# A change to a kernel

A Trainium2 kernel in raw Bass. Each change is traced through the code before it is run; then its result is given, and at the end why.

## The kernel

This version passes the check below. Parts that the changes do not touch are left out, as marked.

~~~python
from contextlib import ExitStack
import concourse.bass as bass
from concourse import mybir
F32 = mybir.dt.float32
F32R = mybir.dt.float32r
BF16 = mybir.dt.bfloat16
U32 = mybir.dt.uint32
I32 = mybir.dt.int32
ALU = mybir.AluOpType
ACT = mybir.ActivationFunctionType
AX = mybir.AxisListType
P = 128
D = 512
# ... lines 14 to 19 left out
XSCALE = float(32) ** -0.5
# ... lines 21 to 29 left out
NBLK = 15
NSH = 16
NDIR = 8
# ... lines 33 to 98 left out
def units_in_order():
    order = []
    for n in range(NCH - 2, NSLOT):
        for kind, slot in enumerate((up_slot, down_slot)):
# ... lines 103 to 140 left out
def build(nc, x, ctx, tails, wq, bq, wk, bk, wv, bv, wo, bo, ak, av, aq, ap_, abp, rw, rb,
          w1, b1, w2, b2, out):
    st = ExitStack()
    with st:
        def sb(name, shape, dt=F32):
            return st.enter_context(nc.sbuf_tensor(name, shape, dt))
        bank = [st.enter_context(nc.psum_tensor(f"bank{i}", [P, 512], F32)) for i in range(2)]
        sc = st.enter_context(nc.psum_tensor("sc", [P, 4, 512], F32))
        bank += [sc[:, i, :] for i in range(4)]
        bank += [st.enter_context(nc.psum_tensor(f"bank{i}", [P, 512], F32)) for i in range(6, 8)]
# ... lines 151 to 215 left out
        tab = sb("tab", [P, NBLK, 3])
# ... lines 217 to 229 left out
        def sb1(name, shape, dt=F32):
            return part1.enter_context(nc.sbuf_tensor(name, shape, dt))
# ... lines 232 to 270 left out
        ring1 = sb("ring1", [P, 2048])
        hr = sb("hr", [P, 2, D])
        wsh2, wsl2 = sb("wsh2", [P, 2048], F32R), sb("wsl2", [P, 2048], F32R)
        ring4 = sb("ring4", [P, 2048])
        xBh = sb("xBh", [P, 4, 256], F32R)
        wsh1 = sb("wsh1", [P, 2048], F32R)
        ring2 = sb("ring2", [P, 2048])
        wsl1 = sb("wsl1", [P, 2048], F32R)
        xBl = sb("xBl", [P, 4, 256], F32R)
        ring3 = sb("ring3", [P, 2048])
        xr = sb("xr", [P, 2, D])
        ring0, ring5 = sb("ring0", [P, 2048]), sb("ring5", [P, 2048])
        hh = sb("hh", [P, 4, D], F32R)
        hl = sb("hl", [P, 4, D], F32R)
        ring6, ring7 = sb("ring6", [P, 2048]), sb("ring7", [P, 2048])
        GT = sb("GT", [P, 1, D], F32R)
        iota512 = sb("iota512", [P, D])
        ring = [ring0, ring1, ring2, ring3, ring4, ring5, ring6, ring7]
        wsh, wsl = [wsh0, wsh1, wsh2], [wsl0, wsl1, wsl2]
        xh, xl = (xAh, xBh), (xAl, xBl)
        hg = hr
        hTh = hh[:, :, :].rearrange("p a (b k) -> p (a b) k", b=4)
# ... lines 293 to 298 stand in the diff
        second = (sm, xa, bot, bpt)
        xrows = nc.dram_tensor("xrows", (4 * P, D), F32, kind="Internal").ap()
        ktail = nc.dram_tensor("ktail", (P, NB * 4 * TAIL), F32, kind="Internal").ap()
        vtail = nc.dram_tensor("vtail", (NB, TAIL, D), F32, kind="Internal").ap()
        table = nc.dram_tensor("table", (NBLK * P, 3), F32, kind="Internal").ap()
        yrows = nc.dram_tensor("yrows", (2 * 4 * P + NBLK * P, D), F32, kind="Internal").ap()
        names = (
            "wo_in aq_in ap_in bk_in small_in ctx_in kt_out vt_out kt_in vt_in rows_in zero_in table_in tab_in even_in odd_in even_out odd_out yz_in y_in out_in "
# ... lines 307 to 316 stand in the diff
        bank_read = [st.enter_context(nc.semaphore(f"bank{i}_read")) for i in (0, 1, 7)]
        wk_in = [st.enter_context(nc.semaphore(f"wk{c}_in")) for c in range(4)]
        tails_in = [st.enter_context(nc.semaphore(f"tails{c}_in")) for c in range(4)]
        wv_in = [st.enter_context(nc.semaphore(f"wv{c}_in")) for c in range(2)]
        wq_in = [st.enter_context(nc.semaphore(f"wq{c}_in")) for c in range(2)]
        x_in = [st.enter_context(nc.semaphore(f"x{h}_in")) for h in range(2)]
        ring_in = [st.enter_context(nc.semaphore(f"ring{i}_in")) for i in range(NR)]
        b1_in = [st.enter_context(nc.semaphore(f"b1_{k}_in")) for k in range(2)]
        pj = [bank[0], bank[1], bank[7]]
        uses = projections()
        use = {u: n for n, u in enumerate(uses)}
        pob = bank[6]
        three = ((0, 0), (0, 1), (1, 0))
        def pj_of(*what):
            return pj[use[what] % 3]
        def read_of(*what):
            return bank_read[use[what] % 3]
        def reads_up_to(u):
            return sum(uses[m][0] != "up" for m in range(u % 3, u + 1, 3))
        def wait_read(e, *what):
            e.wait_ge(read_of(*what), reads_up_to(use[what]))
        def last_use(b_):
            return max(u for u in range(len(uses)) if u % 3 == b_)
        def up_bank(s_):
            return pj_of("up", s_) if s_ < 2 else bank[2 + s_ % 2]
# ... lines 342 to 353 left out
        def key_bank(h, g):
            return bank[g if h else 4 + g]
# ... lines 356 to 390 left out
        def sync(e):
# ... lines 392 to 397 left out
            for src, dst, landed in ((wv, wvt, wv_in), (x, xres, x_in), (wq, wqt, wq_in)):
                for h in range(2):
                    c = slice(2 * h, 2 * h + 2)
# ... lines 401 to 444 left out
            for n in range(NCH):
# ... lines 446 to 457 left out
                if n == 3:
                    e.wait_ge(s["zero_dve"], 2)
# ... lines 460 to 480 left out
            def wait_slot(n):
                m = n - NR
                if m < 32:
                    e.wait_ge(s["wl_dve"], m + 1)
                else:
# ... lines 486 to 489 left out
                    else:
                        e.wait_ge(s["wl_dve"], 32 + 4 * k + q + 1)
# ... lines 492 to 529 left out
            for t in range(4):
                if t < 3:
                    e.wait_ge(s["sum_dve"], t + 1)
                else:
                    e.wait_ge(s["sum_act"], 1)
                e.dma_start(out[t], xres[:, t, :]).then_inc(s["out_in"], 16)
            e.wait_ge(s["out_in"], 64)
        def pool(e):
# ... lines 538 to 566 left out
            def context_lo(i, j):
# ... lines 568 to 572 left out
                e.tensor_tensor(block_lo(i, j), block_raw(i, j), block_hi(i, j).bitcast(F32),
                                ALU.subtract).then_inc(s["cl_pool"], 1)
            def weight_sums(kind, w, n):
# ... lines 576 to 578 left out
                if n == 0:
                    for landed in (wk_in, wv_in)[kind]:
                        e.wait_ge(landed, 16)
                    e.tensor_tensor(out, weight_raw(w, 0, 1), weight_raw(w, 0, 0), ALU.subtract).then_inc(s["wsum_pool"], 1)
                elif n == 1:
                    e.wait_ge(s["wsum_pool"], count)
                    e.tensor_tensor(out, weight_raw(w, 1, 1), sums_[:, 4, :, :], ALU.subtract).then_inc(s["wsum_pool"], 1)
                elif n == 2:
                    e.tensor_tensor(out, weight_raw(w, 1, 1), weight_raw(w, 0, 1), ALU.subtract).then_inc(s["wsum_pool"], 1)
                else:
# ... lines 589 to 593 left out
                    e.tensor_tensor(out, weight_raw(w, 1, 0), sums_[:, 5, :, :], ALU.subtract).then_inc(s["wsum_pool"], 1)
            def weight_lo(kind, hi, lo, n):
# ... lines 596 to 599 left out
                e.tensor_tensor(lo[:, p_, :, :], (wks, wvs)[kind][:, p_, :, :], hi[:, p_, :, :].bitcast(F32),
                                ALU.subtract).then_inc(s["wsl_pool"], 1)
# ... lines 602 to 618 left out
            def rows(l, t):
# ... lines 620 to 622 left out
                e.tensor_scalar(xa[:], xres[:, t, :], mv[:, t, 0:1], rstd[:, t:t + 1], ALU.subtract,
                                ALU.mult).then_inc(s["xa_pool"], 1)
            def attention_scaled(t):
                e.wait_ge(s["nrm_dve"], t + 1)
                e.tensor_tensor(smv, smv, rs[:].unsqueeze(2).to_broadcast([P, 8, 64]), ALU.mult).then_inc(s["nm_pool"], 1)
            def split_lo(t):
                c = slice(P * (t % 2), P * (t % 2) + P)
                e.wait_ge(s["xh_act"], t + 1)
                e.tensor_tensor(xl[t // 2][:, :, c], xaT[:], xh[t // 2][:, :, c].bitcast(F32),
                                ALU.subtract).then_inc(s["xl_pool"], 1)
            def output_weights_lo(t, what):
                e.wait_ge(s["woh_act"], 2 * t + what + 1)
                e.tensor_tensor(wol[:], wqt[:], woh[:].bitcast(F32), ALU.subtract).then_inc(s["wol_pool"], 1)
            def query_weights_lo(h):
                c = slice(2 * h, 2 * h + 2)
                e.wait_ge(s["wqh_act"], h + 1)
                e.tensor_tensor(wol[:, c, :], wqt[:, c, :], woh[:, c, :].bitcast(F32),
                                ALU.subtract).then_inc(s["wql_pool"], 1)
# ... lines 641 to 690 left out
            e.dma_start(tab[:], table.rearrange("(k p) c -> p k c", p=P)).then_inc(s["tab_in"], 16)
# ... lines 692 to 706 left out
            def store(k):
                e.wait_ge(s["yh_act"], k + 1)
                if k == 0:
                    e.wait_ge(s["yz_in"], 16)
                e.indirect_dma_start(yrows, bass.IndirectOffsetOnAxis(ap=tabi[:, 1, k:k + 1], axis=0), yr[:, k % 2, :],
# ... lines 712 to 714 left out
            for k in range(NDIR):
# ... lines 716 to 719 left out
            e.wait_ge(s["even_out"], 16 * ((NDIR + 1) // 2))
            e.wait_ge(s["odd_out"], 16 * (NDIR // 2))
# ... lines 722 to 730 left out
        def pe(e):
            def warm(n, dst):
                for _ in range(n):
                    e.matmul(dst[:, 0:P], ones[:], ones[:], start=True, stop=True, skip_group_check=True)
            def take(*what):
                u = use[what]
                if u >= 3:
                    if uses[u - 3][0] == "up":
                        e.wait_ge(s["ge_act"], uses[u - 3][1] + 1)
# ... lines 740 to 769 left out
            def tail_values(j):
# ... lines 771 to 774 left out
                for c in range(4):
                    if j == 0 and c % 2 == 0:
                        e.wait_ge(s["wvl_dve"], c // 2 + 1)
                    for x_, (a, b) in enumerate(three):
                        m = e.matmul(dst[:], (tail_hi, tail_lo)[a][:, c, col:col + P],
                                     (wvh, wvl)[b][:, 2 * (c // 2):2 * (c // 2) + 2, c % 2, :],
                                     start=(c == 0 and x_ == 0), stop=(c == 3 and x_ == 2))
                m.then_inc(s["vt_pe"], 1)
            def last_values():
                dst = take("vt", 4)
                e.wait_ge(s["th_act"], 5)
                for c in range(4):
                    for g in range(4):
                        m = e.matmul(dst[32 * g:32 * g + 8, 0:P], ce[:, c, :], wvt[:, c, P * g:P * g + P], start=(c == 0),
                                     stop=(c == 3), skip_group_check=True)
                m.then_inc(s["vt_pe"], 1)
            def product(kind, i, j):
# ... lines 792 to 796 left out
                for a in range(2):
                    r, k_ = slice(P * a, P * a + P), 0
                    for c in range(2):
                        for x_, y in three:
                            w, x = (wkh, wkl, wvh, wvl)[(0 if kind == "k" else 2) + x_], (block_hi, block_lo)[y](i, j)
# ... lines 802 to 809 left out
            def scores(n):
# ... lines 811 to 820 left out
                for g in range(4):
                    for h in range(4):
                        r = slice(32 * h, 32 * h + 32)
# ... lines 824 to 827 left out
            def weighted(n):
# ... lines 829 to 838 left out
                for g in range(4):
                    for h in range(4):
                        value = vat[0:kn, P * g + 32 * h:P * g + 32 * h + 32] if tail else \
                            va[:, place(n)[1], P * g + 32 * h:P * g + 32 * h + 32]
                        m = e.matmul(pob[32 * h:32 * h + 32, 64 * g:64 * g + 64], value,
                                     tt[0:kn, n % TR, 256 * h + 64 * g:256 * h + 64 * g + 64],
                                     start=(head and g == 0), stop=(tail and g == 3), skip_group_check=True)
# ... lines 846 to 855 left out
            def output(t):
# ... lines 857 to 862 left out
                else:
                    e.wait_ge(s["wol_pool"], 2 * t + 1)
                    for x_, (c_, w_) in enumerate(((cTh, woh), (cTh, wol), (cTl, woh))):
                        for g in range(4):
                            m = e.matmul(dst[:], c_[:, g, :], w_[:, g, :], start=(x_ == 0 and g == 0),
                                         stop=(x_ == 2 and g == 3))
# ... lines 869 to 934 left out
            def attended(t, b):
                dst = take("o", t, b)
                r = slice(64 * b, 64 * b + 64)
                wait_read(e, "pt", t)
                pv = pT.rearrange("p (h x t) -> p x h t", h=4, x=2)
                for x_ in range(2):
                    m = e.matmul(dst[64 * x_:64 * x_ + 64, 0:256], V2[r, 0:64], pv[r, x_, :, :], start=True, stop=True)
                m.then_inc(s["o_pe"], 1)
            def self_output(t):
# ... lines 944 to 949 left out
                else:
                    e.wait_ge(s["wol_pool"], 2 * t + 2)
                    for x_, (o_, w_) in enumerate(((oTh, woh), (oTh, wol), (oTl, woh))):
                        for hp in range(4):
                            m = e.matmul(dst[:], o_[:, P * hp:P * hp + P], w_[:, hp, :], start=(x_ == 0 and hp == 0),
                                         stop=(x_ == 2 and hp == 3))
                m.then_inc(s["pr_pe"], 1)
            e.wait_ge(s["ones_dve"], 1)
            warm(58, bank[7])
            tail_keys()
            e.wait_ge(s["const_pool"], 2)
            def queries(g):
                for x_, (w_, x__) in enumerate(((woh, xTh), (wol, xTh), (woh, xTl))):
                    for c in range(4):
                        if g == 0 and x_ == 0 and c % 2 == 0:
                            e.wait_ge(s["wqh_act"], c // 2 + 1)
                        if g == 0 and x_ == 1 and c % 2 == 0:
                            e.wait_ge(s["wql_pool"], c // 2 + 1)
                        if g == 0 and x_ == 2 and c == 0:
                            e.wait_ge(s["xt_dve"], 4)
                        m = e.matmul(bank[QUERY[g]][:], w_[:, c, g * P:(g + 1) * P], x__[:, c, :],
                                     start=(x_ == 0 and c == 0), stop=(x_ == 2 and c == 3))
# ... lines 972 to 974 left out
            for t in range(2):
                turn(t, bank[2 + t])
            tail_values(2)
            tail_values(3)
            for t in range(2, 4):
                turn(t, bank[t])
# ... lines 981 to 987 left out
            def shared_up(s_):
                p, r = divmod(s_, NSH)
                un = unit_shared(s_, 0)
                if s_ % 2 == 0:
                    e.wait_ge(s["wl_dve"], un + 1)
# ... lines 993 to 996 left out
                else:
                    e.wait_ge(s["ge_act"], s_ - 1)
# ... lines 999 to 1002 left out
                for i in range(2):
                    dst, k_ = up_bank(s_)[:, 256 * i:256 * i + 256], 0
                    col = 256 * (s_ % 2) + 128 * i
                    for c in range(4):
                        for w_, x_ in ((wsh, xh), (wsh, xl), (wsl, xh)):
                            m = e.matmul(dst, w_[un % 3][:, 512 * c + col:512 * c + col + 128], x_[p][:, c, :],
# ... lines 1009 to 1011 left out
            def shared_down(s_):
                p, r = divmod(s_, NSH)
                un = unit_shared(s_, 1)
                if s_ % 2 == 0:
                    e.wait_ge(s["wl_dve"], un + 1)
# ... lines 1017 to 1022 left out
                for i in range(2):
                    for t in range(2):
                        c0 = 256 * i + P * t
                        for k_, (h_, w_) in enumerate(((hh, wsh), (hh, wsl), (hl, wsh))):
                            m = e.matmul(bank[4 + 2 * p + t][:], h_[:, s_ % 4, c0:c0 + P],
                                         w_[un % 3][:, 512 * (2 * (s_ % 2) + i):512 * (2 * (s_ % 2) + i) + 512],
                                         start=(r == 0 and i == 0 and k_ == 0), stop=True, skip_group_check=True)
                m.then_inc(s["dn_pe"], 1)
            def positions():
# ... lines 1032 to 1034 left out
                for t in range(4):
                    for t_ in range(t + 1):
                        e.matmul(bank[0][:, 8 * t:8 * t + 8], (tri if t_ == t else ones)[:], sel8[:, t_, :],
                                 start=(t_ == 0), stop=(t_ == t))
                for t_ in range(4):
                    m = e.matmul(bank[0][:, 32:40], ones[:], sel8[:, t_, :], start=(t_ == 0), stop=(t_ == 3))
                m.then_inc(s["pos_pe"], 1)
            def turn_weights():
                e.wait_ge(s["rt_dve"], RT_W)
                for t in range(4):
                    m = e.matmul(bank[1][32 * t:32 * t + 32, 0:P], wts[:, t, :], ident[:], start=True, stop=True)
                m.then_inc(s["wt_pe"], 1)
            def output_biases():
                e.wait_ge(s["wT_act"], 1)
                for t in range(4):
                    r = slice(32 * t, 32 * t + 10)
                    m = e.matmul(bank[4 + t][:], wT[r, :], b2t[r, :], start=False, stop=True, skip_group_check=True)
                m.then_inc(s["b2_pe"], 1)
            def turn_fetched(k):
                e.wait_ge(s[("even_in", "odd_in")[k % 2]], 16 * (k // 2) + 16)
                if k == 0:
                    e.wait_ge(s["wT_act"], 1)
                elif k == 1:
                    e.wait_ge(s["ge_act"], 2 * NSH)
                else:
                    e.wait_ge(s["xg_dve"], k)
                for c in range(4):
                    m = e.transpose(bank[3 if k else 1][:, P * c:P * c + P], xr[:, k % 2, P * c:P * c + P], ident[:])
                m.then_inc(s["tg_pe"], 1)
            for n in range(NSLOT):
# ... lines 1065 to 1089 left out
                        shared_up(s_)
                if tile(n, 0) == 3:
                    output(3)
                if tile(n, 2) is not None:
                    turn_rows(tile(n, 2))
                if tile(n, 13) is not None:
                    turn_third(tile(n, 13))
                for b in finished(n)[0]:
                    denominators(b)
                for made_ in products(n):
                    product(*made_)
                if n == NCH - 2:
                    shared_up(0)
                if n == PLACE:
                    positions()
                if n == PLACE + 2:
                    turn_weights()
                if n == PLACE + 10:
                    turn_fetched(0)
                if n > NCH:
                    shared_down(n - NCH - 1)
                if n == PLACE + 4:
# ... lines 1112 to 1132 stand in the diff
                        e.wait_ge(s["rt_dve"], RT_POS)
                    e.wait_ge(ring_in[slot(un)], ring_value(un))
                    if q == 0:
                        e.wait_ge(s["xg_dve"], k + 1)
                    for jj in range(4):
                        for c in range(4):
                            m = e.matmul(bank[q % 2][:, P * jj:P * jj + P],
                                         ring[slot(un)][:, 512 * c + P * jj:512 * c + P * jj + P], xg[:, y, c, :],
                                         start=(c == 0), stop=(c == 3))
                    m.then_inc(s["ru_pe"], 1)
                if k + 1 < NBLK:
                    turn_fetched(k + 1)
                if k == 0:
                    e.wait_ge(s["ge_act"], 2 * NSH)
                elif k <= NDIR:
                    e.wait_ge(s["yh_act"], k)
                for q in range(4):
                    r_ = 32 + 4 * k + q
                    e.wait_ge(s["rh_dve"], 2 * (4 * k + q) + 2)
                    e.wait_ge(s["wl_dve"], r_ + 1)
                    for jj in range(4):
                        j = 4 * q + jj
                        for x_, (h_, w_) in enumerate(((hTh, wsh), (hTh, wsl), (hTl, wsh))):
                            m = e.matmul(bank[2][:], h_[:, j, :], w_[r_ % 3][:, 512 * jj:512 * jj + 512],
                                         start=(j == 0 and x_ == 0), stop=(j == 15 and x_ == 2))
                    m.then_inc(s["rd_pe"], 1)
            def rest(k):
                if k < NBLK:
                    with e.If(blocks > k):
                        routed(k)
                        rest(k + 1)
            for k in range(NE):
                routed(k)
            rest(NE)
# ... lines 1167 to 1173 stand in the diff
                    e.wait_ge(s["ctx_in"], 16 * (i + 1))
                else:
                    e.wait_ge(s["cs_dve"], 4 * i + {5: 1, 2: 2, 3: 3, 4: 4}[j])
                if i == 0 and j == 0:
                    e.wait_ge(s["tl_dve"], 4)
                elif i == 0 and j == 6:
                    e.wait_ge(s["kt_out"], 16)
                elif i and j in (0, 1, 6):
                    e.wait_ge(s["v_pe"], PROD * (i - 1) + j + 1)
                e.copy(block_hi(i, j), block_raw(i, j)).then_inc(s["ch_act"], 1)
            def weight_hi(kind, hi, n):
                p_ = (6, 4, 5, 1)[n]
                e.wait_ge(s["wsum_pool"], SUMMED.index((kind, (2, 0, 1, 3)[n])) + 1)
                e.copy(hi[:, p_, :, :], (wks, wvs)[kind][:, p_, :, :]).then_inc(s["wsh_act"], 1)
            def tail_keys(h, g):
                src = key_bank(h, g)
                e.wait_ge(s["kt_pe"], KEYS.index((h, g)) + 1)
                b = slice(4 * h, 4 * h + 4)
                e.activation(kts[:, b, g, 0:64], src[:, 0:256].rearrange("p (b n) -> p b n", b=4), ACT.Identity,
                             bias=bkt[:, g:g + 1]).then_inc(s["kt_act"], 1)
                e.activation(kts[:, b, g, 64], src[:, 256:260], ACT.Identity, bias=bkt[:, g:g + 1]).then_inc(s["kt_act"], 1)
            def root(l, t):
# ... lines 1196 to 1198 left out
                e.activation(rstd[:, t:t + 1], sd[:, t:t + 1], ACT.Exp, scale=-0.5).then_inc(s["rstd_act"], 1)
# ... lines 1200 to 1203 left out
            def exponentials(t, half):
                e.wait_ge(s["sm_dve"], 2 * t + 2)
                for a in range(4 * half, 4 * half + 4):
                    m = e.activation(smv[:, a, :], smv[:, a, :], ACT.Exp, bias=mx[:, a:a + 1],
                                     accum_out=rs[:, a:a + 1])
                m.then_inc(s["exp_act"], 1)
            def split_hi(t):
# ... lines 1211 to 1213 left out
                e.copy(xh[t // 2][:, :, P * (t % 2):P * (t % 2) + P], xaT[:]).then_inc(s["xh_act"], 1)
            def output_weights_hi(t, what):
# ... lines 1216 to 1220 left out
                e.copy(woh[:], wqt[:]).then_inc(s["woh_act"], 1)
            def weights_hi(m):
# ... lines 1223 to 1231 left out
                e.copy(wsh[m % 3][:], ring[slot(un)][:]).then_inc(s["wh_act"], 1)
            def gelu(s_):
# ... lines 1234 to 1239 left out
                m.then_inc(s["ge_act"], 1)
# ... lines 1241 to 1249 left out
            for h in range(2):
                c = slice(2 * h, 2 * h + 2)
# ... lines 1252 to 1259 left out
            for h in range(2):
                c = slice(2 * h, 2 * h + 2)
# ... lines 1262 to 1267 left out
            for t in range(2):
                turned_hi(t, bank[2 + t])
            for t in range(2, 4):
                turned_hi(t, bank[t])
# ... lines 1272 to 1278 left out
            for g in range(4):
                e.wait_ge(s["q_pe"], g + 1)
                e.activation(qc[:, g, :], bank[QUERY[g]][:], ACT.Identity, bias=bqs[:, g:g + 1],
                             scale=XSCALE).then_inc(s["q_act"], 1)
            for n in range(NSLOT):
# ... lines 1284 to 1287 left out
                for m in group(n):
# ... lines 1289 to 1293 left out
                    for hb in range(2):
                        e.activation(weights_view(m, kn, hb), score_read(m, kn, hb), ACT.Relu,
                                     scale=-1.0).then_inc(s["t_act"], 1)
                for m in group(n):
                    w, kn = m % TR, tokens(m)
                    for hb in range(2):
                        r = slice(512 * hb, 512 * hb + 512)
                        e.wait_ge(s["t_act"], 2 * m + hb + 1)
                        e.activation(tt[0:kn, w, r], tt[0:kn, w, r], ACT.Ln, bias=1.0).then_inc(s["ln_act"], 1)
                    for hb in range(2):
                        r = slice(512 * hb, 512 * hb + 512)
                        e.wait_ge(s["ln_act"], 2 * m + hb + 1)
                        e.activation(tt[0:kn, w, r], tt[0:kn, w, r], ACT.Exp, scale=-1.0).then_inc(s["ex_act"], 1)
# ... lines 1307 to 1318 left out
                if tile(n, 6) is not None and tile(n, 6) < 3:
                    for half in range(2):
                        exponentials(tile(n, 6), half)
# ... lines 1322 to 1330 left out
                if tile(n, 5) == 3:
                    for half in range(2):
                        exponentials(3, half)
                if n == ROUTE:
                    e.wait_ge(s["rt_dve"], RT_DIFF)
                    e.activation(pr[:, :, 1], pr[:, :, 0], ACT.Exp).then_inc(s["gap_act"], 1)
                if n == PLACE + 2:
                    e.wait_ge(s["wt_pe"], 1)
                    e.copy(wT, bank[1][:, 0:P]).then_inc(s["wT_act"], 1)
            e.wait_ge(s["rt_dve"], RT_INT)
            blocks = e.value_load(kint[0:1, 15:16], min_val=0, max_val=NBLK)
            def routed(k):
                y = k % 2
                for q in range(4):
                    if q < 3:
                        weights_hi(32 + 4 * k + q)
                    n = 4 * k + q
                    e.wait_ge(s["ru_pe"], n + 1)
                    if n >= 2:
                        e.wait_ge(s["rh_dve"], 2 * (n - 2) + 2)
                    if q == 0:
                        e.wait_ge(b1_in[k % 2], 16 * (k // 2 + 1))
                    for jj in range(4):
                        j = 4 * q + jj
                        m = e.activation(hg[:, q % 2, P * jj:P * jj + P], bank[q % 2][:, P * jj:P * jj + P], ACT.Gelu,
                                         bias=b1r[:, k, j:j + 1])
                    m.then_inc(s["rg_act"], 1)
                weights_hi(32 + 4 * k + 3)
                e.wait_ge(s["rd_pe"], 4 * k + 4)
                if k == 0:
                    e.wait_ge(s["tab_in"], 16)
# ... lines 1362 to 1371 stand in the diff
                        routed(k)
                        rest(k + 1)
# ... lines 1374 to 1379 stand in the diff
            f = m - 3
            if f < 0:
                return
            if f < 32:
                pair, kind = divmod(UNITS[f], 2)
                e.wait_ge(s[("hu_pe", "dn_pe")[kind]], 2 * pair + 2)
            else:
                e.wait_ge(s["rd_pe"], f - 31)
        def vector(e):
            def tail_keys(h, g):
                src = key_bank(h, g)
                e.wait_ge(s["kt_pe"], KEYS.index((h, g)) + 1)
                b = slice(4 * h, 4 * h + 4)
                e.tensor_scalar(kts[:, b, g, 0:64], src[:, 0:256].rearrange("p (b n) -> p b n", b=4), bkt[:, g:g + 1],
                                None, ALU.add).then_inc(s["kt_dve"], 1)
                e.tensor_scalar(kts[:, b, g, 64], src[:, 256:260], bkt[:, g:g + 1], None, ALU.add).then_inc(s["kt_dve"], 1)
            def tail_values(j):
                src = pj_of("vt", j)
                e.wait_ge(s["vt_pe"], j + 1)
                e.tensor_copy(*((pT[0:104, 0:P], src[0:104, 0:P]) if j == 4 else (va[:, j, :], src[:]))).then_inc(read_of("vt", j), 1)
            def context_sum(i, n):
# ... lines 1401 to 1411 left out
                j, a, b, op = ((5, stg[:, 0, :, :], stg[:, 2, :, :], ALU.subtract),
                               (2, stg[:, 3, :, :], block_sum(i, 5), ALU.subtract),
                               (3, stg[:, 2, :, :], stg[:, 3, :, :], ALU.add),
                               (4, stg[:, 1, :, :], block_sum(i, 2), ALU.subtract))[n]
# ... lines 1416 to 1466 left out
            def rows(l, t):
# ... lines 1468 to 1470 left out
                e.tensor_scalar(xa[:] if l else xn[:, t, :], xres[:, t, :], mv[:, t, 0:1], rstd[:, t:t + 1],
                                ALU.subtract, ALU.mult).then_inc(s["xa_dve" if l else "xn_dve"], 1)
            def turned_lo(t, src):
                e.wait_ge(s["xth_act"], t + 1)
                e.tensor_tensor(xTl[:, :, t * P:(t + 1) * P], src[:].rearrange("p (c k) -> p c k", c=4),
                                xTh[:, :, t * P:(t + 1) * P].bitcast(F32), ALU.subtract).then_inc(s["xt_dve"], 1)
# ... lines 1477 to 1493 left out
            def masked(t):
# ... lines 1495 to 1497 left out
                e.scalar_tensor_tensor(smv, pj_of("sc", t)[:].rearrange("p (a s) -> p a s", s=64), ASCALE,
                                       mask[:].unsqueeze(1).to_broadcast([P, 8, 64]), ALU.mult,
# ... lines 1500 to 1503 left out
                e.tensor_scalar(mx[:], mx[:], -1.0, None, ALU.mult).then_inc(s["sm_dve"], 1)
            def softmax(t):
                e.wait_ge(s["exp_act"], 2 * t + 2)
                e.reciprocal(rs[:], rs[:]).then_inc(s["nrm_dve"], 1)
                if t == 3:
                    e.wait_ge(s["nrm_dve"], t + 1)
                    e.tensor_tensor(smv, smv, rs[:].unsqueeze(2).to_broadcast([P, 8, 64]),
                                    ALU.mult).then_inc(s["nrm_dve"], 1)
# ... lines 1512 to 1514 left out
            def attended(t, b):
# ... lines 1516 to 1520 left out
                else:
# ... lines 1522 to 1525 left out
                    e.tensor_tensor(lv, src, hv.bitcast(F32), ALU.subtract).then_inc(read_of("o", t, b), 1)
# ... lines 1527 to 1534 left out
            def split_lo(t):
                c = slice(P * (t % 2), P * (t % 2) + P)
                e.wait_ge(s["xh_act"], t + 1)
                e.tensor_tensor(xl[t // 2][:, :, c], xaT[:], xh[t // 2][:, :, c].bitcast(F32),
                                ALU.subtract).then_inc(s["xl_dve"], 1)
# ... lines 1540 to 1542 left out
            def weights_split(m):
                e.wait_ge(s["wh_act"], m + 1)
                e.tensor_tensor(wsl[m % 3][:], ring[slot(unit_split(m))][:], wsh[m % 3][:].bitcast(F32),
                                ALU.subtract).then_inc(s["wl_dve"], 1)
            def hidden(s_):
                e.wait_ge(s["ge_act"], s_ + 1)
# ... lines 1549 to 1552 left out
                e.tensor_scalar(hh[:, s_ % 4, :], hr[:, s_ % 2, :], 0.5, None, ALU.mult).then_inc(s["hd_dve"], 1)
                e.wait_ge(s["hd_dve"], 2 * s_ + 1)
                e.scalar_tensor_tensor(hl[:, s_ % 4, :], hr[:, s_ % 2, :], 0.5, hh[:, s_ % 4, :].bitcast(F32), ALU.mult,
                                       ALU.subtract).then_inc(s["hd_dve"], 1)
# ... lines 1557 to 1561 left out
            def normalised(b):
# ... lines 1563 to 1567 left out
                e.tensor_tensor(cU[:, y, :, :], cU[:, y, :, :], rden.rearrange("p (g q) -> p g q", g=4),
                                ALU.mult).then_inc(s["cr_dve"], 1)
                e.wait_ge(s["cr_dve"], c0 + 1)
                qs = slice(64 * y, 64 * y + 64)
# ... lines 1572 to 1578 left out
                e.tensor_tensor(cTl[:, :, qs], cU[:, y, :, :], cTh[:, :, qs].bitcast(F32),
                                ALU.subtract).then_inc(s["cr_dve"], 1)
# ... lines 1581 to 1588 left out
            for c in range(4):
                e.wait_ge(s["wkh_act"], c + 1)
                e.tensor_tensor(direct_row(wkl, c), weight_row(wkt, c), direct_row(wkh, c).bitcast(F32),
                                ALU.subtract).then_inc(s["wkl_dve"], 1)
                e.wait_ge(s["th_act"], c + 1)
                e.tensor_tensor(tail_lo[:, c, :], tail_raw[:, c, :], tail_hi[:, c, :].bitcast(F32),
                                ALU.subtract).then_inc(s["tl_dve"], 1)
            for h in range(2):
                c = slice(2 * h, 2 * h + 2)
                e.wait_ge(s["wvh_act"], h + 1)
                e.tensor_tensor(wvl[:, c, :, :], halves_of(wvt, h), wvh[:, c, :, :].bitcast(F32),
                                ALU.subtract).then_inc(s["wvl_dve"], 1)
# ... lines 1601 to 1616 left out
            for t in range(2):
                turned_lo(t, bank[2 + t])
            for j in range(1, 4):
                tail_values(j)
            for t in range(2, 4):
                turned_lo(t, bank[t])
# ... lines 1623 to 1625 left out
            e.tensor_tensor(bkd[:], bkt[:, 2:4], bkt[:, 0:2], ALU.subtract).then_inc(s["bias_dve"], 1)
            e.wait_ge(s["small_in"], 224)
            e.tensor_scalar(bqs[:], bqt[:], XSCALE, None, ALU.mult).then_inc(s["bias_dve"], 1)
            e.wait_ge(s["iota_pool"], 6)
            e.tensor_copy(iota8[:], iotai[:, 0:8]).then_inc(s["iota_dve"], 1)
            e.memset(blank[:], 0.0).then_inc(s["zero_dve"], 1)
            e.wait_ge(s["zero_dve"], 1)
            e.tensor_copy(blank[:, :, 2], iotai[:, 248:248 + NBLK]).then_inc(s["zero_dve"], 1)
# ... lines 1634 to 1642 left out
            def experts_chosen():
# ... lines 1644 to 1648 left out
                step(e.tensor_tensor(pr[:, :, 0], top[:, :, 1], top[:, :, 0], ALU.subtract))
# ... lines 1650 to 1654 left out
            def expert_weights():
                e.wait_ge(s["gap_act"], 1)
                step(e.tensor_scalar(pr[:, :, 2], pr[:, :, 1], 1.0, None, ALU.add))
                step(e.reciprocal(pr[:, :, 2], pr[:, :, 2]))
                step(e.tensor_tensor(pr[:, :, 3], pr[:, :, 2], pr[:, :, 1], ALU.mult))
                for n_ in range(2):
                    step(e.tensor_tensor(ohw[:, n_, :, :], oh[:, n_, :, :],
                                         pr[:, :, 2 + n_:3 + n_].to_broadcast([P, 4, 8]), ALU.mult))
                step(e.memset(wts[:], 0.5))
                step(e.tensor_tensor(wts[:, :, 0:8], ohw[:, 0, :, :], ohw[:, 1, :, :], ALU.add))
            def block_starts():
                e.wait_ge(s["pos_pe"], 1)
                step(e.tensor_copy(cnt[:], bank[0][:, 32:40]))
# ... lines 1668 to 1672 left out
                for n_, d in enumerate((1, 2, 4)):
# ... lines 1674 to 1676 left out
            def token_places():
# ... lines 1678 to 1680 left out
                step(e.tensor_scalar(kexp[:, 0:15], kexp[:, 0:15], 7.0, None, ALU.min))
                step(e.tensor_copy(kexp[:, 15:16], end[:, 7:8]))
                step(e.tensor_copy(kint[:], kexp[:]))
                step(e.tensor_tensor(base[:], end, nbk[:, 1, :], ALU.subtract))
                step(e.scalar_tensor_tensor(gsl[:], base[:].unsqueeze(1).to_broadcast([P, 4, 8]), 128.0,
                                            bank[0][:, 0:32].rearrange("p (t e) -> p t e", t=4), ALU.mult, ALU.add))
                step(e.tensor_tensor(gse[:], oh[:], gsl[:].unsqueeze(1).to_broadcast([P, 2, 4, 8]), ALU.mult))
                step(e.tensor_reduce(gs[:], gse[:], AX.X, ALU.add))
            def placed():
                step(e.tensor_copy(gsi[:], gs[:]))
                step(e.tensor_copy(pay[:, :, :, 0], toki[:].unsqueeze(1).to_broadcast([P, 2, 4])))
                for n_ in range(2):
                    step(e.tensor_copy(pay[:, n_, :, 1], pr[:, :, 2 + n_]))
                    step(e.tensor_scalar(pay[:, n_, :, 2], pay[:, n_, :, 0], 4.0 * P * n_, None, ALU.add))
            def listed():
                e.wait_ge(s["tab_in"], 16)
                step(e.tensor_copy(tabi[:], tab[:, :, 0:3:2].rearrange("p k c -> p c k")))
                e.wait_ge(s["wide_pool"], 1)
                e.wait_ge(s["pr_pe"], 4)
                e.tensor_copy(iota512[:], iotaw).then_inc(s["wide_dve"], 1)
                e.wait_ge(s["wide_dve"], 1)
# ... lines 1702 to 1712 stand in the diff
                e.wait_ge(s["tg_pe"], k + 1)
                if k >= 2:
                    e.wait_ge(s["ru_pe"], 4 * (k - 2) + 4)
                e.tensor_copy(xg[:, y, :, :],
                              bank[3 if k else 1][:].rearrange("p (c k) -> p c k", c=4)).then_inc(s["xg_dve"], 1)
            for n in range(NSLOT):
                i, d = part_of(n) if n < NCH else (NPART, 0)
                last = i % PER_BATCH == PER_BATCH - 1
                if n % PER == 0 and 0 < n <= NCH:
                    batch_sums(n // PER - 1)
                if n == NCH - 5:
                    weights_split(0)
                if d == 0 and i + 1 < NPART:
                    for m in range(3):
                        context_sum(i + 1, m)
                if d == 0 and 1 <= i <= 4:
                    residual(i - 1)
                t = tile(n, 0)
                if t is not None:
                    if t == 0:
                        e.wait_ge(s["xr_dve"], 4)
# ... lines 1734 to 1780 left out
                        context_sum(i + 1, 3)
                if n == NCH - 4:
                    weights_split(1)
                for b in finished(n)[1]:
                    normalised(b)
                for s_ in in_slot(n, gelu_slot, 2 * NSH):
                    hidden(s_)
                if n >= NCH:
                    for m in in_slot(n, split_slot, 32):
                        weights_split(m)
                if n == PLACE + 2:
                    token_places()
                if n == ROUTE:
                    experts_chosen()
                if n == ROUTE + 1:
                    expert_weights()
                if n == PLACE + 1:
                    block_starts()
                if n == PLACE + 2:
                    placed()
                if n == PLACE + 7:
                    listed()
# ... lines 1803 to 1808 stand in the diff
                        weights_split(32 + 4 * k + q)
                    n = 4 * k + q
                    e.wait_ge(s["rg_act"], n + 1)
                    if k:
                        e.wait_ge(s["rd_pe"], 4 * k)
                    hv = hg[:, q % 2, :].rearrange("p (j n) -> p j n", j=4)
                    e.tensor_copy(hTh[:, 4 * q:4 * q + 4, :], hv).then_inc(s["rh_dve"], 1)
                    e.wait_ge(s["rh_dve"], 2 * n + 1)
                    e.tensor_tensor(hTl[:, 4 * q:4 * q + 4, :], hv, hTh[:, 4 * q:4 * q + 4, :].bitcast(F32),
# ... lines 1818 to 1832 stand in the diff
                        routed(k)
                        rest(k + 1)
            for k in range(NE):
# ... lines 1836 to 1841 stand in the diff
                e.tensor_tensor(xres[:, t, :], bank[4 + t][:], xres[:, t, :], ALU.add).then_inc(s["sum_dve"], 1)
        block = st.enter_context(nc.Block())
        block.tensor(pe)
        block.vector(vector)
        block.scalar(act)
        block.gpsimd(pool)
        block.sync(sync)
def kernel(**inputs):
    import numpy as np
    import concourse.bacc as bacc
    from concourse.bass_utils import run_bass_kernel_spmd as run
    a = {k: np.asarray(v) for k, v in inputs.items()}
    c = np.ascontiguousarray
    def rows(w):
        return c(w.reshape(4, P, -1).transpose(1, 0, 2))
    def spread(v):
        return c(np.broadcast_to(v.reshape(1, -1), (P, v.size)))
    ctxT = a["ctx_1024"].transpose(0, 2, 1).reshape(NB, 4, P, SKV).transpose(0, 2, 1, 3)
    arrays = {"x": c(a["x"].reshape(4, P, D).transpose(1, 0, 2))}
    parts = ctxT[:, :, :, 0:3 * D].reshape(NB, P, 2, 2, 3, 2, 256)
    arrays["ctx"] = c(parts.transpose(0, 4, 1, 5, 2, 3, 6)).reshape(NPART, P, 4 * D)
# ... lines 1863 to 1893 left out
~~~

## The check

Each version is built for the chip and then run in the instruction-level simulator with its race detector on. The run must end, and the outputs must be finite and agree with the reference within bounds. A version can fail by a data race, a semaphore race, a deadlock, NaN or inf, wrong values, a read of memory that it has not written, or a refusal by the build. The simulator fills memory that was never written with NaN and refuses most reads of bytes that still belong to an earlier tile.

## Change 1, to the kernel above

~~~diff
--- before.py
+++ after.py
@@ -293,6 +293,8 @@
         hTl = hl[:, :, :].rearrange("p a (b k) -> p (a b) k", b=4)
         yh = xAh[:, 0:2, :].rearrange("p b k -> p (b k)")
         yl = xAl[:, 0:2, :].rearrange("p b k -> p (b k)")
+        halves = (slice(0, 256), slice(256, 512))
+        tw = sb("tw", [P, 1])
         xg = xT[:, 2:4, :].rearrange("p a (t k) -> p a t k", t=4)
         iotaw = xT[:, 0, :].bitcast(I32)
         yr = xT[:, 0:2, :]
@@ -307,10 +309,10 @@
             "kt_pe vt_pe k_pe v_pe s_pe p_pe d_pe wo_pe xt_pe q_pe xa_pe q2_pe kv_pe s2_pe pt_pe o_pe pr_pe t3_pe gate_pe pos_pe wt_pe tg_pe "
             "b2_pe hu_pe dn_pe ru_pe rd_pe sc_pe end_pe "
             "wkh_act wvh_act wsh_act th_act kt_act ch_act t_act ln_act ex_act rstd_act xth_act wqh_act q_act "
-            "exp_act woh_act xh_act gap_act wT_act ge_act wh_act rg_act yh_act sum_act "
+            "exp_act woh_act xh_act gap_act wT_act ge_act wh_act rg_act yh_act last_act sum_act "
             "eps_dve iota_dve ones_dve cs_dve un_dve wkl_dve wvl_dve tl_dve kt_dve bias_dve xr_dve f_dve "
             "cr_dve bn_dve xn_dve xa_dve xt_dve sm_dve oh_dve nrm_dve xl_dve rt_dve hd_dve "
-            "zero_dve wide_dve wl_dve xg_dve gt_dve rh_dve yl_dve none_dve last_dve sum_dve "
+            "zero_dve wide_dve wl_dve xg_dve gt_dve rh_dve yl_dve none_dve tw_dve last_dve sum_dve "
             "const_pool mask_pool iota_pool unit_pool cl_pool da_pool k2_pool bp_pool wide_pool add_pool xa_pool nm_pool wol_pool xl_pool wql_pool wsum_pool wsl_pool"
         ).split()
         s = {n: st.enter_context(nc.semaphore(n)) for n in names}
@@ -1112,21 +1114,26 @@
                     output_biases()
             e.wait_ge(s["rt_dve"], RT_INT)
             blocks = e.value_load(kint[0:1, 15:16], min_val=0, max_val=NBLK)
-            def scattered(signal):
+            def scattered():
                 for t in range(4):
-                    for x_, y_ in enumerate((yh, yl)):
+                    for y_ in (yh, yl):
                         m = e.matmul(bank[4 + t][:], GT[:, 0, P * t:P * t + P], y_, start=False, stop=True,
                                      skip_group_check=True)
-                    if signal == "end_pe" or t == 3:
-                        m.then_inc(s[signal], 1)
+                m.then_inc(s["sc_pe"], 1)
+            def scattered_last(t, half):
+                r = halves[half]
+                for y_ in (yh, yl):
+                    m = e.matmul(bank[4 + t][:, r], GT[:, 0, P * t:P * t + P], y_[:, r], start=False, stop=True,
+                                 skip_group_check=True)
+                return m
             def routed(k):
                 y = k % 2
                 for q in range(4):
                     un = unit_routed(k, q, 0)
                     if q == 1 and k > NDIR:
-                        e.wait_ge(s["yl_dve"], k - NDIR)
+                        e.wait_ge(s["yl_dve"], 2 * (k - NDIR))
                         e.wait_ge(s["gt_dve"], k - NDIR)
-                        scattered("sc_pe")
+                        scattered()
                     if 4 * k + q >= 2:
                         e.wait_ge(s["rg_act"], 4 * k + q - 1)
                     else:
@@ -1167,7 +1174,13 @@
             e.wait_ge(s["add_pool"], 8)
             e.matmul(bank[7][:], ident[:], xres[:, 3, :], start=False, stop=True, skip_group_check=True)
             e.wait_ge(s["last_dve"], 1)
-            scattered("end_pe")
+            for t in (0, 2):
+                scattered_last(t, 0)
+                scattered_last(t + 1, 0)
+                if t == 0:
+                    e.wait_ge(s["last_dve"], 2)
+                scattered_last(t, 1).then_inc(s["end_pe"], 1)
+                scattered_last(t + 1, 1).then_inc(s["end_pe"], 1)
         def act(e):
             def context_hi(i, j):
                 if j in (0, 1, 6):
@@ -1362,10 +1375,14 @@
                 elif 2 <= k <= NDIR + 1:
                     e.wait_ge(s[("even_out", "odd_out")[k % 2]], 16 * (k // 2))
                 if k == NDIR:
-                    e.wait_ge(s["none_dve"], 3)
+                    e.wait_ge(s["none_dve"], 4)
                 elif k > NDIR:
                     e.wait_ge(s["sc_pe"], k - NDIR)
-                e.activation(yr[:, y, :] if k < NDIR else yh, bank[2][:], ACT.Identity, scale=tab[:, k, 1:2]).then_inc(s["yh_act"], 1)
+                if k < NDIR:
+                    e.activation(yr[:, y, :], bank[2][:], ACT.Identity, scale=tab[:, k, 1:2]).then_inc(s["yh_act"], 1)
+                else:
+                    for r in halves:
+                        e.activation(yh[:, r], bank[2][:, r], ACT.Identity, scale=tab[:, k, 1:2]).then_inc(s["yh_act"], 1)
             def rest(k):
                 if k < NBLK:
                     with e.If(blocks > k):
@@ -1374,6 +1391,7 @@
             for k in range(NE):
                 routed(k)
             rest(NE)
+            e.drain().then_inc(s["last_act"], 1)
             e.wait_ge(s["end_pe"], 4)
             e.copy(xres[:, 3, :], bank[7][:]).then_inc(s["sum_act"], 1)
         def wait_weights(e, m):
@@ -1702,11 +1720,13 @@
             def nothing_scattered():
                 for dst in (yh, yl, GT[:, 0, :]):
                     e.tensor_scalar(dst, iota512[:], -1.0, None, ALU.is_equal).then_inc(s["none_dve"], 1)
+                e.memset(tw[:], 0.0).then_inc(s["none_dve"], 1)
             def selection(k):
                 if k == NDIR:
-                    e.wait_ge(s["none_dve"], 3)
+                    e.wait_ge(s["none_dve"], 4)
                 if k > NDIR:
                     e.wait_ge(s["sc_pe"], k - NDIR)
+                e.tensor_copy(tw[:], tab[:, k, 1:2]).then_inc(s["tw_dve"], 1)
                 e.tensor_scalar(GT[:, 0, :], iota512[:], tab[:, k, 0:1], None, ALU.is_equal).then_inc(s["gt_dve"], 1)
             def fetched(k):
                 y = k % 2
@@ -1803,6 +1823,10 @@
                 if n == PLACE + 10:
                     fetched(0)
             blocks = e.value_load(kint[0:1, 15:16], min_val=0, max_val=NBLK)
+            def rounding(scale, half):
+                r = halves[half]
+                return e.scalar_tensor_tensor(yl[:, r], bank[2][:, r], scale, yh[:, r].bitcast(F32), ALU.mult,
+                                              ALU.subtract)
             def routed(k):
                 for q in range(4):
                     if q < 3:
@@ -1818,15 +1842,17 @@
                                     ALU.subtract).then_inc(s["rh_dve"], 1)
                     if q == 2 and k == 4:
                         nothing_scattered()
+                    if q == 1 and k > NDIR:
+                        e.wait_ge(s["yh_act"], NDIR + 2 * (k - NDIR))
+                        rounding(tab[:, k - 1, 1:2], 1).then_inc(s["yl_dve"], 1)
                     if q == 2 and k >= NDIR:
                         selection(k)
                     if q == 3 and k + 1 < NBLK:
                         fetched(k + 1)
                 weights_split(32 + 4 * k + 3)
                 if k >= NDIR:
-                    e.wait_ge(s["yh_act"], k + 1)
-                    e.scalar_tensor_tensor(yl, bank[2][:], tab[:, k, 1:2], yh.bitcast(F32), ALU.mult,
-                                           ALU.subtract).then_inc(s["yl_dve"], 1)
+                    e.wait_ge(s["yh_act"], NDIR + 2 * (k - NDIR) + 1)
+                    rounding(tab[:, k, 1:2], 0).then_inc(s["yl_dve"], 1)
             def rest(k):
                 if k < NBLK:
                     with e.If(blocks > k):
@@ -1836,6 +1862,9 @@
                 routed(k)
             rest(NE)
             e.drain().then_inc(s["last_dve"], 1)
+            e.wait_ge(s["last_dve"], 1)
+            e.wait_ge(s["last_act"], 1)
+            rounding(tw[:, 0:1], 1).then_inc(s["last_dve"], 1)
             e.wait_ge(s["add_pool"], 8)
             for t in range(3):
                 e.wait_ge(s["end_pe"], t + 1)
~~~

### Trace

1. The hunks in order:
 - `halves` and a new SBUF tensor `tw` [P,1] F32.
 - New semaphores `last_act`, `tw_dve`.
 - PE: `scattered()` always increments `sc_pe`; `scattered_last(t, half)` covers half a bank; the q==1 wait becomes `yl_dve >= 2*(k-NDIR)`.
 - PE tail: half 0 of two banks, then `last_dve >= 2`, then half 1, with `end_pe` incremented four times.
 - ACT: `none_dve` wait 3→4; for k >= NDIR, yh is written in two halves, each incrementing `yh_act`.
 - ACT tail: a drain incrementing `last_act`.
 - DVE: `tw` memset in `nothing_scattered`, then a copy into `tw` in `selection`.
 - DVE: `rounding(scale, half)`. Half 0 runs at the end of `routed(k)`. Half 1 runs in q==1 of the next block, or after the drain for the last block.

2. `tw` and `halves`. `tw` is 4 bytes per partition, so space hardly moves. First write is `e.memset(tw[:], 0.0)` in block 4; the copy from `tab[:, k, 1:2]` follows `e.wait_ge(s["none_dve"], 4)` at k=8. A [P,1] F32 scalar from SBUF is legal on VectorE. Both names are defined before the engine functions use them.

3. Counts of `none_dve`: three is_equal writes plus the memset give 4, matching both changed waits. It is reached in block 4, q==2, well before block 8. This closes.

4. Counts of `yh_act`. Blocks 0 to 7 give 8. Block 8 gives 9 and 10, block 9 gives 11 and 12. DVE half 0 waits `NDIR + 2*(k-NDIR) + 1`: 9 at k=8, 11 at k=9. DVE half 1, run in block k, waits `NDIR + 2*(k-NDIR)`: 10 at k=9, the second half of block 8. PE waits `yh_act >= k` only for k <= NDIR, that is at most 8, so the doubled count does not disturb it. The counts agree.

5. Counts of `yl_dve`. Block 8 gives 1 at its end. The half 1 increment, to 2, stands in DVE `routed(9)` at q==1. PE at k=9, q==1 waits `yl_dve >= 2`. So the PE wait for k=9 depends on a DVE instruction inside block 9, not block 8 as before. What does that instruction itself wait for?

6. DVE in block 9, in program order. q=0: n=36, waits `rg_act >= 37` and `rd_pe >= 36`, then writes hTh and hTl. q=1: n=37; `weights_split(32+36+1)`; then `e.wait_ge(s["rg_act"], n + 1)`, which is `rg_act >= 38`; then the hTh copy and hTl subtraction; only after these comes `if q == 1 and k > NDIR:` with `rounding(tab[:, k - 1, 1:2], 1).then_inc(s["yl_dve"], 1)`. The queue is strict FIFO, as the Trainium skill's TensorE page says of VectorE, so the rounding does not pass the wait in front of it.

7. ACT in block 9. Each q does one `m.then_inc(s["rg_act"], 1)`, so blocks 0 to 8 give 36, block 9 q=0 gives 37, and q=1 gives 38. Before the q=1 Gelu ACT runs `e.wait_ge(s["ru_pe"], n + 1)` with n=37: `ru_pe >= 38`.

8. PE in block 9. `ru_pe` rises once per q: 36 after block 8, 37 after q=0 of block 9. At q=1 the body begins with `e.wait_ge(s["yl_dve"], 2 * (k - NDIR))`, that is 2, then `scattered()`, then the `rg_act` and ring waits, and then the up matmuls whose last one increments `ru_pe` to 38. So `ru_pe` 38 needs `yl_dve` 2.

9. The cycle closes: PE waits for `yl_dve` 2 (DVE), DVE waits for `rg_act` 38 (ACT), ACT waits for `ru_pe` 38 (PE). Can any other increment meet one of these? `yl_dve` is incremented only by the two rounding calls, and before this point has 1. `rg_act` and `ru_pe` have one increment per q each. Nothing outside the three engines touches them. In the earlier code the wait was `k - NDIR` = 1, met by the end of block 8, so the q=1 wait had no such dependence. The cycle holds on every schedule that enters block 9.

10. Is block 9 entered? `for k in range(NE): routed(k)` is unconditional, and `rest(NE)` continues while `blocks > k`. The definition of `NE` is left out. The tables have 8 expert columns and 512 tokens with two choices each, so 1024 rows over 8 experts in blocks of 128, at most 15 (`NBLK`). Block 9 needs at least 10 blocks, which happens when two experts hold more than 128 rows each. An average of exactly 128 per expert makes that nearly certain for ordinary inputs.

11. An earlier place, block 8. ACT half 0 raises `yh_act` to 9, then ACT reads `bank[2][:, 256:512]` for half 1. DVE, released at 9, reads `bank[2][:, 0:256]`. Nothing orders these two reads. The skill's PSUM page counts reads by ScalarE and VectorE in the same bank and quadrant as a collision, disjoint columns included. The bytes are only read and differ, so an ordinary race check on memory sees no conflict. Whether the simulator flags two reads of one bank is not settled by the code. This stands as a possible earlier failure on timing.

12. bank[2] reuse: the block 9 down matmuls come after PE's q==1 wait, so the half 1 read of block 8 would be finished before they overwrite the bank. Block 9's yh writes wait `sc_pe >= 1`, after the scatter. `selection(9)` also waits `sc_pe >= 1` before overwriting GT and `tw`. These are sound apart from the cycle.

13. The tail: `last_dve` gets 1 from the drain, 2 from the half 1 rounding. That rounding waits `last_act >= 1`, after ACT's drain, so yh half 1 is written. PE half 0 products need yl half 0, covered by `last_dve >= 1`; half 1 products follow `last_dve >= 2`. `end_pe` rises to 4 in the order t = 0, 1, 2, 3, which fits DVE's `t + 1` and ACT's 4. PE's yh half 0 reads are covered through DVE's `yh_act` wait. No fault here.

14. Weighing: the PE, DVE and ACT wait cycle in block 9, q==1 is certain once ten blocks are used. The unordered pair of bank 2 reads in block 8 comes earlier but is only a possible report. The forecast is a hang, with PE held at `yl_dve >= 2`.

Verdict before the run: it deadlocks (chance of passing: 4 in 100).

### Result

The version failed with a data race.

~~~text
PsumBankConflict: PSUM bank conflict (core 0): DVE READ(sc) and the earlier Activation READ(sc) both use PSUM bank 2, partitions 0-31, and nothing orders them: the earlier instruction is Activation instruction #1184 and engine DVE is only synchronized with Activation instructions through #1183.
Prior Instruction I-18016 : ACT Activation out=[dt.float32r@xAh_set+256:[[1024, 128], [1, 256]]] in=[dt.float32@sc_set+256:[[2048, 128], [1, 256]], 0, dt.float32@tab_set+25:[[45, 128], [1, 1]], 0] func=ActivationFunctionType.Identity  update:S[yh_act]++1
Current Instruction I-15214 : DVE TensorScalarPtr wait:S[yh_act]>=9 out=[dt.float32r@xAl_set:[[1024, 128], [1, 256]]] in=[dt.float32@sc_set:[[2048, 128], [1, 256]], dt.float32@tab_set+25:[[45, 128], [1, 1]], dt.float32@xAh_set:[[1024, 128], [1, 256]]] op0=AluOpType.mult reverse0=False op1=AluOpType.subtract reverse1=False apply_transpose=False is_tensor_scalar_addr=False is_scalar_tensor_tensor=True is_tensor_tensor_scan=False negate_second_output=False  update:S[yl_dve]++1
~~~

## Trying a fix

Step 11: DVE I-15214, released at `yh_act` 9, reads bank 2 beside ACT I-18016, instruction #1184, whose increment is 10. The half 0 rounding must await both halves. Step 9's cycle remains behind it: the half 1 rounding must precede the `rg_act` 38 wait, so it moves to q == 0.

~~~diff
--- before.py
+++ after.py
@@ -1843,5 +1843,5 @@
                     if q == 2 and k == 4:
                         nothing_scattered()
-                    if q == 1 and k > NDIR:
+                    if q == 0 and k > NDIR:
                         e.wait_ge(s["yh_act"], NDIR + 2 * (k - NDIR))
                         rounding(tab[:, k - 1, 1:2], 1).then_inc(s["yl_dve"], 1)
@@ -1852,5 +1852,5 @@
                 weights_split(32 + 4 * k + 3)
                 if k >= NDIR:
-                    e.wait_ge(s["yh_act"], NDIR + 2 * (k - NDIR) + 1)
+                    e.wait_ge(s["yh_act"], NDIR + 2 * (k - NDIR) + 2)
                     rounding(tab[:, k, 1:2], 0).then_inc(s["yl_dve"], 1)
             def rest(k):
~~~

With `yh_act` at 10, ACT has finished both reads of bank 2 before DVE starts. In block 9 the half 1 rounding then needs only `rg_act` 37, which PE's q == 0 supplies, so `yl_dve` reaches 2 before PE's q == 1 wait must pass. No count changes, no space is added. The untested tail, with its drain on ACT and its half-bank products, is the main remaining risk; its orders appear closed. Chance of passing: 88 in 100.

The patched version passed the check.

The run confirms that the `sc` bank report is gone and the check passes; the patched version was not run on a chip. The patch cures it, giving up the overlap of ACT's half 1 with DVE's half 0.

The move to `q == 0` was not tested alone. It acts only from block 9 on, and with `NE` and the inputs left out nothing printed shows that block 9 ran. Both "must" claims are too strong: ACT's half 1 could await `yl_dve`, or PE's wait move later. "needs only `rg_act` 37" omits `rd_pe` 36 and the `wh_act` 69 of `weights_split` in the same q.

## Why change 1 failed

The rule is the Trainium skill's PSUM page's: two engines may not access one bank in the same 32-partition quadrant unordered, even when both only read disjoint columns.

Before the change, one activation read all of `bank[2][:]`, and DVE's wait for `k + 1` meant that ACT had finished with the bank.

A chip would be harmed where the reads overlap: that page measured ScalarE-read against VectorE-read raising `PSUM_COLLISION` with wrong data. Overlap here is likely, since ACT's second half follows directly; not run on a chip.

The trace in hindsight. Step 11 went wrong. It found the exact pair and cited the collision rule, then held that "an ordinary race check on memory sees no conflict" and left it as "a possible earlier failure on timing". The check asks for an ordering, and the printed code shows no wait between the second activation and the DVE read, so no particular timing was needed.

Step 14 carried the error on, ranking a block 9 hang above a block 8 pair that comes before it.

Step 10's condition is too loose: two experts with 512 rows each both hold more than 128, yet by that step's own count they fill only 8 blocks.

The cycle in steps 5 to 9 recounts correctly and is a second fault wherever block 9 runs, but the reported failure came first, so no run showed it. The patched version lacks it: `yl_dve` reaches 2 in DVE's q == 0, ahead of the wait for `rg_act` 38.

To carry over. When a PSUM read is split into halves with an increment per half, check that no other engine's wait on the first increment lets it touch that bank in the same quadrant while the second half is pending; two reads of disjoint columns still conflict.
